# A change to a kernel

A Trainium2 kernel in raw Bass. Each change is traced through the code before it is run; then its result is given, and at the end why.

## The inputs

From the reference program:

~~~python
kernel_name = 'mk_cond_resid_d4_seqx_r2_c4d35f'
~~~

The reference program's inputs, by name, type and shape:

~~~text
x: float32 [16, 512, 512]
cond_1024: float32 [16, 512]
L0_cond_W1: float32 [512, 512]
L0_cond_b1: float32 [512]
L0_cond_W2: float32 [512, 512]
L0_cond_b2: float32 [512]
L1_cond_Wx: float32 [512, 512]
L1_cond_Wh: float32 [512, 512]
L1_cond_b: float32 [512]
L2_cond_W_f: float32 [512, 512]
L2_cond_b_f: float32 [512]
L2_cond_W_i: float32 [512, 512]
L2_cond_b_i: float32 [512]
L2_cond_W_h: float32 [512, 512]
L2_cond_b_h: float32 [512]
L3_cond_base_layer: float32 [512, 512]
L3_cond_w1: float32 [512, 512]
L3_cond_b1: float32 [512]
L3_cond_w2: float32 [512, 8192]
L3_cond_b2: float32 [8192]
L3_cond_ln_g: float32 [512]
L3_cond_ln_b: float32 [512]
~~~

## The kernel

This version passes the check below. Parts that the changes do not touch are left out, as marked.

~~~python
from contextlib import ExitStack
import concourse.bass as bass
from concourse import mybir
P = 128
B, T, D = 16, 512, 512
C = D // P
TS = 32
NBLK = T // TS
TOK = B * TS
RANK = 8
PADB = 32
PAIR = 2 * RANK
YR = 3 * PAIR
EPS2 = 1e-8
LN_EPS = 1e-5
PIECES = 8
PW = TOK // PIECES
OCT = 8
RING = 2
SEG = TS + 1
HALF = B // 2
NT = T // P
F32, F32R, F16, I32 = mybir.dt.float32, mybir.dt.float32r, mybir.dt.float16, mybir.dt.int32
ALU, ACT, AX = mybir.AluOpType, mybir.ActivationFunctionType, mybir.AxisListType
QUOTA = 6
GM = 3 * C
CARRIED = 10
GROUPS = [("x", 0), ("x", 1), ("x", 2), ("x", 3), ("f", 0), ("i", 0), ("f", 1), ("i", 1), ("c", 0), ("f", 2), ("i", 2), ("c", 1),
          ("f", 3), ("i", 3), ("c", 2), ("c", 3)]
LAST_GROUPS = GROUPS[C:]
ACT_WORK = {1: [("x2h", 0), ("x2h", 1)], 2: [("x2h", 2), ("x2h", 3)], 3: [("x", 0), ("g", 3)], 4: [("x", 1)], 6: [("x", 2)], 8: [("x", 3)],
            10: [("f", 0)], 12: [("i", 0)], 13: [("x1h", 0)], 14: [("f", 1)], 16: [("i", 1)], 17: [("x1h", 1)], 19: [("g", 0)], 20: [("f", 2)],
            21: [("x1h", 2)], 22: [("i", 2)], 23: [("g", 1)], 25: [("x1h", 3)], 26: [("f", 3)], 28: [("i", 3)], 29: [("g", 2)]}
DVE_EARLY = {0: [("r", 3, 6)], 2: [("k", 1, 0)], 4: [("k", 1, 1)], 5: [("k", 2, 0)], 6: [("k", 2, 1)], 7: [("k", 3, 0)], 8: [("k", 3, 1)],
             14: [("r", 0, 0)], 15: [("r", 0, 3)], 16: [("r", 0, 6)], 18: [("r", 1, 0)], 19: [("r", 1, 3)], 20: [("r", 1, 6)],
             22: [("k", 0, 0)], 24: [("r", 2, 0)], 25: [("r", 2, 2)], 26: [("r", 2, 5)], 28: [("k", 0, 1)], 30: [("r", 3, 0)], 31: [("r", 3, 3)]}
DVE_LATE = {0: [("r", 3, 7)], 1: [("n", 2)], 2: [("p", 1, 0)], 3: [("n", 3)], 4: [("p", 1, 1)], 5: [("p", 2, 0)], 6: [("p", 2, 1)],
# ... lines 38 to 42 left out
X_STEP, X_QUOTA = 9, 3
UNITS = {3 + (9 * u + 4) // 5: u for u in range(4 * C)}
ACT_FIRST = {}
for _step, _item in ([(2 + m, ("x1h1", m)) for m in range(C)] + [(7 + n, ("w", n)) for n in range(C)] + [(13 + 4 * m + 1, ("x", m)) for m in range(C)]
                     + [(15 + n, ("w", C + n)) for n in range(C)] + [(21 + n, ("w", 2 * C + n)) for n in range(C)]
                     + [(28 + m, ("x1h", m)) for m in range(C)]):
    ACT_FIRST.setdefault(_step, []).append(_item)
DVE_FIRST_EARLY = {m + 1: [("x11", m)] for m in range(C)}
DVE_FIRST_LATE = {3: [("hgT",)], 15: [("x1", 0)], 18: [("x1", 1)], 21: [("x1", 2)], 24: [("x1", 3)]}
for _g in range(C - 1):
    DVE_FIRST_LATE.setdefault(5 + (9 * (C * _g + C - 1) + 4) // 5, []).append(("l", _g))
SLOTS = B * C
def build(nc, a, out):
    with ExitStack() as ctx:
        def sb(name, shape, dt=F32):
            return ctx.enter_context(nc.sbuf_tensor(name, shape, dt))
        def ps(name, shape):
            return ctx.enter_context(nc.psum_tensor(name, shape, F32))
        def sem(name):
            return ctx.enter_context(nc.semaphore(name))
        x2_d, g_d, n_d = (nc.dram_tensor(s, [B, P, C, T], F32, kind="Internal").ap() for s in ("x2_d", "g_d", "n_d"))
        xa_d = nc.dram_tensor("xa_d", [RANK, B, D], F32, kind="Internal").ap()
        xb_d = nc.dram_tensor("xb_d", [B, RANK, D], F32, kind="Internal").ap()
        xs_d = nc.dram_tensor("xs_d", [2, B, RANK, D], F32, kind="Internal").ap()
# ... lines 67 to 70 left out
        hbuf = sb("hbuf", [P, RING * OCT, C, B])
# ... lines 72 to 74 left out
        with ExitStack() as early:
            late1, late2 = (early.enter_context(nc.sbuf_tensor(f"late{e}", [P, C, D], F32)) for e in (1, 2))
        x1hi, x1lo = sb("x1hi", [P, C, TOK], F32R), sb("x1lo", [P, C, TOK], F32R)
        with ExitStack() as early:
            stage1, stage2 = (early.enter_context(nc.sbuf_tensor(f"stage{e}", [P, C, D], F32)) for e in (1, 2))
        x2hi, x2lo = sb("x2hi", [P, C, TOK], F32R), sb("x2lo", [P, C, TOK], F32R)
        gates = sb("gates", [P, 6, TOK])
        fbuf, ibuf, rbuf = gates[:, 0:2], gates[:, 2:4], gates[:, 4:6]
        with ExitStack() as early:
            c2s = early.enter_context(nc.sbuf_tensor("c2s", [P, C, D], F32))
        gst = sb("gst", [P, C, B, SEG])
        nst = sb("nst", [P, 2, TOK])
        with ExitStack() as early:
            row = early.enter_context(nc.sbuf_tensor("row", [1, 3, D], F32))
            cent = early.enter_context(nc.sbuf_tensor("cent", [B, D], F32))
        pout = sb("pout", [P, C, B, SEG])
        hs = sb("hs", [P, C, 2, B], F16)
        pre0, pre = sb("pre0", [P, C, B]), sb("pre", [P, C, B])
        gate2, h0wh = sb("gate2", [P, C, B]), sb("h0wh", [P, C, B])
        bias4 = sb("bias4", [P, 4, C])
        sbx, bias = bias4[:, 0, :], {k: bias4[:, n + 1, :] for n, k in enumerate("fic")}
        whs = sb("whs", [P, 4])
        warm = sb("warm", [P, 1])
        xa = sb("xa", [P, C, B, PAIR], F32R)
        xag = [sb(f"xag{q}", [P, C, YR], F32R) for q in range(2)]
        xar = sb("xar", [P, D])
        aeT, hT, hgT = (sb(s, [P, C, PADB]) for s in ("aeT", "hT", "hgT"))
# ... lines 102 to 104 left out
        recb, aux, spare, konst = ps("recb", [P, TOK]), ps("aux", [P, TOK]), ps("spare", [P, TOK]), ps("konst", [P, TOK])
        bank = [ps(f"bank{i}", [P, TOK]) for i in range(4)]
        rec = recb[:, 0:C * 2 * B].rearrange("p (c a b) -> p c a b", c=C, a=2)
        turned = recb[:, 2 * P:3 * P]
        by_batch = turned.rearrange("p (c b) -> p c b", c=C)[:, :, 0:B]
        z, z3 = aux[:, 0:P], spare[:, 0:P]
        cols = aux[:, P:P + C * B].rearrange("p (c b) -> p c b", c=C)
        xat = aux[:].rearrange("p (c r b) -> p c r b", c=C, r=RANK)
        lrp = [aux, spare]
        pz = spare[:, 0:HALF * SEG]
        w1T, w2T, w1h, wx, wh = stage1[:], chunked(xw[1]), xt[2][:], xt[3][:], gates[:, 0:C]
        raw = xt[3][:]
        ring = [flat(stage2[:]), flat(stage1[:]), flat(gates[:, 0:C])]
        lr = [rbuf[:, e, :].rearrange("p (r d) -> p r d", r=RANK) for e in range(2)]
        crow = xar[0:B, :]
        ln_rows = xa[0:B].bitcast(F32).rearrange("p c b r -> p (c b r)")
# ... lines 121 to 134 left out
        d_raw = {"f": d_f, "i": d_i, "c": d_c}
        d_ring, d_lr = [sem(f"p_d_ring{e}") for e in range(3)], [sem(f"p_d_lr{e}") for e in range(2)]
        (s_id, s_one, s_cols, s_colsT, s_z, s_zc, s_v, s_sg, s_turn, s_turned, s_ln, s_ae, s_mx, s_amx, s_wh, s_wxh, s_wxl, s_w3h, s_w3l,
         s_hyp, s_lr, s_h0) = (
            sem("p_" + s) for s in ("s_id s_one s_cols s_colsT s_z s_zc s_v s_sg s_turn s_turned s_ln s_ae s_mx s_amx s_wh s_wxh s_wxl s_w3h s_w3l "
                                    "s_hyp s_lr s_h0").split())
        (s_x1, s_x1h, s_x1l, s_xp, s_xw, s_rec, s_pre0, s_pre, s_h, s_hs, s_x2, s_x2h, s_x2l, s_lowd, s_f, s_i, s_c, s_fs, s_is, s_gs, s_r, s_fr,
         s_in, s_g, s_n, s_zero, s_car, s_P, s_X) = (
            sem("r_" + s) for s in ("s_x1 s_x1h s_x1l s_xp s_xw s_rec s_pre0 s_pre s_h s_hs s_x2 s_x2h s_x2l s_lowd s_f s_i s_c s_fs s_is s_gs s_r s_fr "
                                    "s_in s_g s_n s_zero s_car s_P s_X").split())
        d_x, d_g, d_X = ([sem(f"r_d_{s}{m}") for m in range(C)] for s in ("x", "g", "X"))
        d_n = [sem(f"r_d_n{e}") for e in range(2)]
        d_xar, d_xb, d_xs, d_base, s_xat, s_xah, s_xal, s_xbh, s_xbl, s_b2, s_bh, s_bl = (
            sem("b_" + s) for s in "d_xar d_xb d_xs d_base s_xat s_xah s_xal s_xbh s_xbl s_b2 s_bh s_bl".split())
        d_e = {k: [sem(f"t_d_e{k}{q}") for q in range(2)] for k in "gnx"}
        d_t = {k: [[sem(f"t_d_{k}{q}{h}") for h in range(2)] for q in range(2)] for k in "gnx"}
        d_xbs, d_out = [sem(f"t_d_xbs{q}") for q in range(2)], [sem(f"t_d_out{t}") for t in range(NT)]
        (s_gc, s_nc, s_xc, s_one2, s_S, s_u, s_H, s_x3, s_x3h, s_x3l, s_xag, s_pm, s_yp, s_yh, s_yl, s_op, s_o) = (
            sem("t_" + s) for s in "s_gc s_nc s_xc s_one2 s_S s_u s_H s_x3 s_x3h s_x3l s_xag s_pm s_yp s_yh s_yl s_op s_o".split())
        made = {"x": s_xp, "f": s_f, "i": s_i, "c": s_c}
        def emptied(kind):
            return {"x": s_xw, "f": s_fs, "i": s_is, "c": s_n}[kind]
        def loaded(eng, kind, k):
# ... lines 158 to 172 left out
            def load_x(q, m):
                if q:
                    sp.wait_ge(d_x[m], 16 * q)
                if q >= 4:
                    sp.wait_ge(d_X[m], 16 * (q - 3))
                sp.dma_start(xt[q % 4][:, m, :], a["x"][q, m]).then_inc(d_x[m], 16)
            def columns(dst, b, m):
                return dst[:, :, m, b * TS:(b + 1) * TS].rearrange("b p t -> p b t")
            def spill_g(b, m):
                sp.wait_ge(s_g, C * b + m + 1)
                sp.dma_start(columns(g_d, b, m), gst[:, m, :, 1:SEG]).then_inc(d_g[m], 16)
            def spill_n(b, m):
                sp.wait_ge(s_n, C * b + m + 1)
                sp.dma_start(columns(n_d, b, m), nst[:, m % 2, :].rearrange("p (b t) -> p b t", t=TS)).then_inc(d_n[m % 2], 16)
            def spill_X(b, m):
                sp.wait_ge(s_X, C * b + m + 1)
                sp.dma_start(columns(x2_d, b, m), xt[b % 4][:, m, :].rearrange("p (b t) -> p b t", t=TS)).then_inc(d_X[m], 16)
            def unit(u):
                g, k = u // C, u % C
                if u == 1:
                    sp.wait_ge(s_z, 1)
                elif u == 2:
                    sp.wait_ge(s_wh, 8)
                    sp.wait_ge(s_z, 3)
                elif u >= 3:
                    sp.wait_ge(s_hyp, u - 2)
                sp.dma_start(ring[u % 3], a["w2"][k * P:(k + 1) * P, g * C * D:(g + 1) * C * D]).then_inc(d_ring[u % 3], 16)
            def gate_weight(n):
                if n:
                    sp.wait_ge(s_w3l, C * n)
                else:
                    sp.wait_ge(s_wxl, C)
                sp.dma_start(raw, a[("Wf", "Wi", "Wc")[n]]).then_inc((d_f, d_i, d_c)[n], 16)
            def factors_out(g):
                sp.wait_ge(s_lr, g + 1)
                for e in range(C):
                    src, d0 = lr[g % 2][e * PADB:e * PADB + B], (g % 2 * C + e) * (D // RANK)
                    dst = xa_d.rearrange("r b d -> b r d") if g < 2 else xb_d
                    sp.dma_start(dst[:, :, d0:d0 + D // RANK], src).then_inc(d_lr[g % 2], 16)
# ... lines 212 to 254 left out
            def leftovers(b):
                spill_n(b, 2)
                spill_n(b, 3)
                spill_g(b, 3)
                for m in range(1, C):
                    spill_X(b, m)
                    if m > 1 and b + 4 < NBLK:
                        load_x(b + 4, m - 1)
                if b + 4 < NBLK:
                    load_x(b + 4, C - 1)
            def within(b):
                spill_g(b, 0)
                spill_n(b, 0)
                spill_g(b, 1)
                spill_n(b, 1)
                spill_X(b, 0)
                spill_g(b, 2)
                if b + 4 < NBLK:
                    load_x(b + 4, 0)
# ... lines 274 to 317 left out
            def last_g(m):
                spill_g(last, m)
                sp.dma_start(gin[1][:, m, mid:T], gst[:, m, 1, 1:SEG]).then_inc(d_e["g"][1], 16)
            def last_n(m):
                spill_n(last, m)
                sp.dma_start(nin[1][:, m, mid:T], nst[:, m % 2, TS:2 * TS]).then_inc(d_e["n"][1], 16)
            def last_X(m):
                spill_X(last, m)
                sp.dma_start(xin[1][:, m, mid:T], xt[3][:, m, TS:2 * TS]).then_inc(d_e["x"][1], 16)
# ... lines 327 to 339 left out
            def load(kind, b, h):
                q, pair = b % 2, slice(2 * h, 2 * h + 2)
                sp.wait_ge({"g": s_S, "n": s_x3, "x": s_x3l}[kind], C * (b - 2) + 2 * h + 2)
                sp.dma_start(target[kind][q][:, pair, :], source[kind][b, :, pair, :]).then_inc(d_t[kind][q][h], 16)
            def load_factor(b):
                q = b % 2
                if b >= 2:
                    sp.wait_ge(s_op, NT * (b - 1))
                else:
                    sp.wait_ge(s_c, C * NBLK)
                for n, k in enumerate((0, 0, 1, 1, 0, 0)):
                    sp.dma_start(xbs[q][n * RANK:(n + 1) * RANK].bitcast(F32), xs_d[k, b]).then_inc(d_xbs[q], 16)
            def store(b, t):
                sp.wait_ge(s_o, NT * b + t + 1)
                sp.dma_start(out[b, t * P:(t + 1) * P, :], oout[:, t, :]).then_inc(d_out[t], 16)
# ... lines 355 to 380 left out
        def _(pe):
            def step(j, t):
                pe.wait_ge(s_hs, TS * j + t + 1)
                for k in range(C):
                    for m in range(C):
                        for w in (wh_hi, wh_lo):
                            last = nc.tensor.matmul(rec[:, m].rearrange("p a b -> p (a b)"), w[:, k, m * P:(m + 1) * P],
                                                    hs[:, k].rearrange("p a b -> p (a b)"),
                                                    start=(k == 0 and m == 0 and w is wh_hi), stop=(k == C - 1),
                                                    skip_group_check=True)
                last.then_inc(s_rec, 1)
            def bank_free(j, n):
                if n >= C and (GROUPS[n - C][0] != "x" or j + 1 < NBLK):
                    kind, m = GROUPS[n - C]
                    pe.wait_ge(emptied(kind), C * (j + 1 if kind == "x" else j - 1) + m + 1)
                elif j <= 1:
                    pe.wait_ge(s_xw, C * j + n + 1)
                else:
                    kind, m = GROUPS[3 * C + n % C]
                    pe.wait_ge(emptied(kind), C * (j - 2) + m + 1)
            def group_part(n, lo, hi, j):
                kind, m = GROUPS[n]
                b = j + 1 if kind == "x" else j - 1
                if lo == 0:
                    bank_free(j, n)
                    if kind == "x":
                        pe.wait_ge(s_x1h, C * (b + 1))
                        pe.wait_ge(s_x1l, C * (b + 1))
                    else:
                        pe.wait_ge(s_x2h, C * (b + 1))
                        pe.wait_ge(s_x2l, C * (b + 1))
                        if b == 0:
                            pe.wait_ge(s_w3l, 3 * C)
                whi, wlo = split[kind]
                ahi, alo = (x1hi, x1lo) if kind == "x" else (x2hi, x2lo)
                for e in range(lo, hi):
                    k, (w, act) = e // 3, ((whi, ahi), (wlo, ahi), (whi, alo))[e % 3]
                    last = nc.tensor.matmul(bank[n % C][:], w[:, k, m * P:(m + 1) * P], act[:, k, :], start=(e == 0), stop=(e == GM - 1))
                if hi == GM:
                    last.then_inc(made[kind], 1)
            def factor_piece(u):
                g, k = u // C, u % C
                pe.wait_ge(d_ring[u % 3], 16 * (u // 3 + 1))
                if u == 0:
                    pe.wait_ge(s_turned, 4)
                if k == 0 and g >= 2:
                    pe.wait_ge(s_lr, g - 1)
                for e in range(C):
                    last = nc.tensor.matmul(lrp[g % 2][e * PADB:(e + 1) * PADB, :], hgT[:, k, :], ring[u % 3][:, e * D:(e + 1) * D],
                                            start=(k == 0), stop=(k == C - 1), tile_position=(0, e * PADB))
                last.then_inc(s_hyp, 1)
            def dense(lhs, w, n, z):
                for c in range(C):
                    for e in range(C):
                        last = nc.tensor.matmul(z[e * PADB:(e + 1) * PADB, :], lhs[:, c, :], w[:, c, e * P:(e + 1) * P],
                                                start=(c == 0), stop=(c == C - 1 and n is None), tile_position=(0, e * PADB))
                for e in range(C if n is not None else 0):
                    last = nc.tensor.matmul(z[e * PADB:(e + 1) * PADB, :], ones[:], row[:, n, e * P:(e + 1) * P],
                                            start=False, stop=True, tile_position=(0, e * PADB))
                last.then_inc(s_z, 1)
            def turn(src, dst):
                nc.tensor.transpose(dst, src[:], ident[:]).then_inc(s_turn, 1)
# ... lines 443 to 480 left out
            pe.wait_ge(s_wh, 8)
            pe.wait_ge(s_turned, 3)
            at = 0
            for t in range(TS):
# ... lines 485 to 492 left out
            for j in range(1, NBLK):
                for t in range(TS):
                    step(j, t)
                    for n, lo in ((e // GM, e % GM) for e in range(t * QUOTA, (t + 1) * QUOTA)):
                        if GROUPS[n][0] != "x" or j + 1 < NBLK:
                            group_part(n, lo, lo + 1, j)
                    if j == NBLK - 1 and t == 2:
                        pe.wait_ge(d_xar, 16)
                        for c in range(C):
                            last = nc.tensor.transpose(xat[:, c].rearrange("p r b -> p (r b)"), xar[:, c * P:(c + 1) * P], ident[:])
                        last.then_inc(s_xat, 1)
            b = NBLK - 1
            for n, (kind, m) in enumerate(LAST_GROUPS):
                before, chunk = GROUPS[3 * C + n] if n < C else LAST_GROUPS[n - C]
                pe.wait_ge(emptied(before), C * (b - 1 if n < C else b) + chunk + 1)
                whi, wlo = split[kind]
                for k in range(C):
                    if n == 0:
                        pe.wait_ge(s_x2h, C * b + k + 1)
                    for w in (whi, wlo):
                        nc.tensor.matmul(bank[n % C][:], w[:, k, m * P:(m + 1) * P], x2hi[:, k, :], start=(k == 0 and w is whi), stop=False)
                if n == 0:
                    pe.wait_ge(s_x2l, C * b + C // 2)
                    pe.wait_ge(s_lowd, C // 2)
                for k in range(C):
                    last = nc.tensor.matmul(bank[n % C][:], whi[:, k, m * P:(m + 1) * P], x2lo[:, k, :], start=False, stop=(k == C - 1))
                last.then_inc(made[kind], 1)
            def chunk_products(b, m):
# ... lines 521 to 534 left out
                for t in range(NT):
                    if m == 0 and b:
                        pe.wait_ge(s_o, NT * (b - 1) + t + 1)
                    elif m == 0:
                        kind, chunk = LAST_GROUPS[2 * C + t]
                        pe.wait_ge(emptied(kind), C * (NBLK - 1) + chunk + 1)
                    tok = slice(t * P, (t + 1) * P)
                    for e, (x3, w) in enumerate(((x3hi, bhi), (x3lo, bhi), (x3hi, blo))):
                        last = nc.tensor.matmul(bank[t][:], x3[q][:, m, tok], w[:, m, :], start=(m == 0 and e == 0), stop=False)
                last.then_inc(s_pm, 1)
            for b in range(B):
# ... lines 546 to 549 left out
                for t in range(NT):
                    nc.tensor.matmul(bank[t][:], ys[b % 2][:, t * P:(t + 1) * P], xbs[b % 2], start=False, stop=True).then_inc(s_op, 1)
        @block.scalar
        def _(act):
            unscale = act.alloc_register("unscale")
            def tanh(j, t):
                o = (TS * j + t) // OCT
                act.wait_ge(s_pre, TS * j + t + 1)
                if t % OCT == 0 and o >= RING:
                    act.wait_ge(s_x2, o - RING + 1)
                nc.scalar.activation(hs[:, :, 0, :], pre[:], ACT.Tanh, scale=unscale).then_inc(s_h, 1)
                nc.scalar.activation(hbuf[:, t % (RING * OCT)], pre[:], ACT.Tanh, scale=unscale).then_inc(s_h, 1)
            def x1_high(q, m):
                act.wait_ge(s_x1, C * q + m + 1)
                if q:
                    act.wait_ge(s_xp, C * q)
                nc.scalar.copy(x1hi[:, m, :], xt[q % 4][:, m, :]).then_inc(s_x1h, 1)
            def input_products(q, m):
                act.wait_ge(s_xp, C * q + m + 1)
                nc.scalar.activation(xw[q % 2][:, :, m, :].rearrange("p t b -> p b t"), bank[m][:].rearrange("p (b t) -> p b t", t=TS),
                                     ACT.Identity, bias=sbx[:, m:m + 1], scale=whs[:, 2:3]).then_inc(s_xw, 1)
            def x2_high(b, m):
                act.wait_ge(s_x2, C * (b + 1))
                if b:
                    act.wait_ge(s_c, C * b)
                else:
                    act.wait_ge(s_hyp, C * C)
                    act.wait_ge(s_w3l, 3 * C)
                nc.scalar.copy(x2hi[:, m, :], xt[b % 4][:, m, :]).then_inc(s_x2h, 1)
            def gate(b, kind, m, n):
                act.wait_ge(made[kind], C * b + m + 1)
                if C * b + m >= 2:
                    act.wait_ge(s_g if kind == "f" else s_n, C * b + m - 1)
                nc.scalar.activation((fbuf if kind == "f" else ibuf)[:, m % 2, :], bank[n % C][:], ACT.Sigmoid,
                                     bias=bias[kind][:, m:m + 1]).then_inc(emptied(kind), 1)
            def forget_share(b, m):
                act.wait_ge(s_fr, C * b + m + 1)
                if b:
                    act.wait_ge(d_g[m], 16 * b)
                    act.wait_ge(s_P, 2 * (C * (b - 1) + m + 1))
                else:
                    act.wait_ge(s_zero, 2)
                nc.scalar.activation(gst[:, m, :, 1:SEG], fbuf[:, m % 2, :].rearrange("p (b t) -> p b t", t=TS), ACT.Copy, bias=EPS2).then_inc(s_g, 1)
            def weight_high(n):
                act.wait_ge(d_raw["fic"[n // C]], 16)
                nc.scalar.copy(split["fic"[n // C]][0][:, n % C, :], raw[:, n % C, :]).then_inc(s_w3h, 1)
            def base_high(c):
                act.wait_ge(s_b2, c + 1)
                nc.scalar.copy(bhi[:, c, :], braw[:, c, :]).then_inc(s_bh, 1)
# ... lines 599 to 631 left out
            for j in range(1, NBLK):
                for t in range(TS):
                    tanh(j, t)
                    for kind, m in ACT_WORK.get(t, []):
                        if kind == "x1h":
                            if j + 2 < NBLK:
                                x1_high(j + 2, m)
                            elif j + 1 == NBLK:
                                base_high(m)
                        elif kind == "x":
                            if j + 1 < NBLK:
                                input_products(j + 1, m)
                            elif m == 3:
                                act.wait_ge(s_xat, 1)
                                nc.scalar.copy(xa[:, :, :, 0:RANK], xat.rearrange("p c r b -> p c b r")).then_inc(s_xah, 1)
                            elif m == 2:
                                act.wait_ge(d_xb, 16)
                                nc.scalar.copy(xbh.bitcast(F32R), xbraw).then_inc(s_xbh, 1)
                        elif kind == "x2h":
# ... lines 651 to 657 left out
            def factor_groups(b):
                if b >= 2:
                    act.wait_ge(s_yp, b - 1)
                nc.scalar.copy(xag[b % 2][:].rearrange("p c (g r) -> p c g r", r=PAIR),
                               xa[:, :, b:b + 1, :].to_broadcast([P, C, 3, PAIR])).then_inc(s_xag, 1)
            def last_g(m):
                forget_share(NBLK - 1, m)
                act.wait_ge(s_g, C * (NBLK - 1) + m + 1)
                nc.scalar.copy(gin[0][:, m, T - TS:T], gst[:, m, 0, 1:SEG]).then_inc(s_gc, 1)
            def x3_high(k):
                b, m = k // C, k % C
                act.wait_ge(s_x3, k + 1)
                if b >= 2:
                    act.wait_ge(s_pm, k - 2 * C + 1)
                else:
                    act.wait_ge((s_f, s_i)[b], C * NBLK)
                nc.scalar.copy(x3hi[b % 2][:, m, :], xin[b % 2][:, m, :]).then_inc(s_x3h, 1)
            def y_high(b):
                act.wait_ge(s_yp, b + 1)
                if b >= 2:
                    act.wait_ge(s_op, NT * (b - 1))
                else:
                    act.wait_ge(s_c, C * NBLK)
                nc.scalar.copy(ys[b % 2], yp[b % 2][0:YR, :]).then_inc(s_yh, 1)
            def put_out(b, t):
                act.wait_ge(s_op, NT * b + t + 1)
                if b:
                    act.wait_ge(d_out[t], 16 * b)
                nc.scalar.copy(oout[:, t, :], bank[t][:]).then_inc(s_o, 1)
# ... lines 687 to 717 left out
        def _(pool):
            def x1_low(q, m):
                pool.wait_ge(s_x1h, C * q + m + 1)
                nc.gpsimd.tensor_tensor(x1lo[:, m, :], xt[q % 4][:, m, :], x1hi[:, m, :].bitcast(F32), ALU.subtract).then_inc(s_x1l, 1)
            def x2_low(b, m):
                pool.wait_ge(s_x2h, C * b + m + 1)
                nc.gpsimd.tensor_tensor(x2lo[:, m, :], xt[b % 4][:, m, :], x2hi[:, m, :].bitcast(F32), ALU.subtract).then_inc(s_x2l, 1)
            def add_h(j, s):
                pool.wait_ge(s_h, 2 * (TS * j + OCT * (s + 1)))
                if s == 0:
                    pool.wait_ge(s_x1l, C * (j + 1))
                xs = xt[j % 4][:].rearrange("p c (b t) -> p c b t", t=TS)[:, :, :, s * OCT:(s + 1) * OCT]
                r = s % RING * OCT
                nc.gpsimd.tensor_tensor(xs, xs, hbuf[:, r:r + OCT].rearrange("p t c b -> p c b t"), ALU.add).then_inc(s_x2, 1)
            def shares(b, m):
                pool.wait_ge(s_r, PIECES * (C * b + m + 1))
                nc.gpsimd.tensor_tensor(ibuf[:, m % 2, :], ibuf[:, m % 2, :], rbuf[:, m % 2, :], ALU.mult).then_inc(s_in, 1)
                nc.gpsimd.tensor_tensor(fbuf[:, m % 2, :], fbuf[:, m % 2, :], rbuf[:, m % 2, :], ALU.mult).then_inc(s_fr, 1)
            def add_P(b, m):
                pool.wait_ge(s_P, 2 * (C * b + m + 1))
                pool.wait_ge(s_x2l, C * (b + 1) if b + 1 < NBLK else C * b + C // 2)
                if b + 1 == NBLK:
                    pool.wait_ge(s_lowd, C // 2)
                xs = xt[b % 4][:, m, :].rearrange("p (b t) -> p b t", t=TS)
                nc.gpsimd.tensor_tensor(xs, xs, pout[:, m, :, 1:SEG], ALU.add).then_inc(s_X, 1)
            def weight_low(n):
                k = "fic"[n // C]
                pool.wait_ge(s_w3h, n + 1)
                nc.gpsimd.tensor_tensor(split[k][1][:, n % C, :], raw[:, n % C, :], split[k][0][:, n % C, :].bitcast(F32), ALU.subtract).then_inc(s_w3l, 1)
            nc.gpsimd.memset(ident[:], 0.0).then_inc(s_id, 1)
# ... lines 748 to 777 left out
                def low(m):
                    if j + 2 < NBLK:
                        x1_low(j + 2, m)
                    elif j + 1 == NBLK:
                        pool.wait_ge(s_bh, m + 1)
                        nc.gpsimd.tensor_tensor(blo[:, m, :], braw[:, m, :], bhi[:, m, :].bitcast(F32), ALU.subtract).then_inc(s_bl, 1)
# ... lines 784 to 795 left out
            def times_n(k):
                b, m = k // C, k % C
                loaded(pool, "n", k)
                pool.wait_ge(s_S, k + 1)
                nc.gpsimd.tensor_tensor(nin[b % 2][:, m, :], nin[b % 2][:, m, :], scan[k % 4], ALU.mult).then_inc(s_u, 1)
            def x3_low(k):
                b, m = k // C, k % C
                pool.wait_ge(s_x3h, k + 1)
                nc.gpsimd.tensor_tensor(x3lo[b % 2][:, m, :], xin[b % 2][:, m, :], x3hi[b % 2][:, m, :].bitcast(F32), ALU.subtract).then_inc(s_x3l, 1)
            def last_X(m):
                add_P(last, m)
                if m == 0:
                    pool.wait_ge(d_e["x"][0], 16)
                pool.wait_ge(s_X, C * last + m + 1)
                nc.gpsimd.tensor_copy(xin[0][:, m, T - TS:T], xt[3][:, m, 0:TS]).then_inc(s_xc, 1)
# ... lines 811 to 838 left out
        def _(dve):
            def x1_gated(q, m):
                dve.wait_ge(d_x[m], 16 * (q + 1))
                xs = xt[q % 4][:, m, :].rearrange("p (b t) -> p b t", t=TS)
                nc.vector.tensor_tensor(xs, xs, gate2[:, m, :].unsqueeze(2).to_broadcast([P, B, TS]), ALU.mult).then_inc(s_x1, 1)
            def gate_sum(b, m):
                dve.wait_ge(s_fs, C * b + m + 1)
                dve.wait_ge(s_is, C * b + m + 1)
                if C * b + m >= 2:
                    dve.wait_ge(s_in, C * b + m - 1)
                    dve.wait_ge(s_fr, C * b + m - 1)
                nc.vector.scalar_tensor_tensor(rbuf[:, m % 2, :], fbuf[:, m % 2, :], EPS2, ibuf[:, m % 2, :], ALU.add, ALU.add).then_inc(s_gs, 1)
            def recip(b, m, e, n=1):
                if e == 0:
                    dve.wait_ge(s_gs, C * b + m + 1)
                piece = rbuf[:, m % 2, e * PW:(e + n) * PW]
                nc.vector.reciprocal(piece, piece).then_inc(s_r, n)
            def new_info(b, m, n):
                dve.wait_ge(s_c, C * b + m + 1)
                dve.wait_ge(s_in, C * b + m + 1)
                if 2 * b + m // 2:
                    dve.wait_ge(d_n[m % 2], 16 * (2 * b + m // 2))
                if b == NBLK - 1 and m >= 2:
                    dve.wait_ge(d_e["n"][1], 64)
                nc.vector.scalar_tensor_tensor(nst[:, m % 2, :], bank[n % C][:], bias["c"][:, m:m + 1], ibuf[:, m % 2, :],
                                               ALU.add, ALU.mult).then_inc(s_n, 1)
            def carry(b, m, h):
                part = slice(h * HALF, (h + 1) * HALF)
                if C * b + m + h:
                    dve.wait_ge(s_P, 2 * (C * b + m) + h)
                src = pout[:, m, part, TS] if b else condT[:, m, part]
                nc.vector.tensor_copy(pz.rearrange("p (b t) -> p b t", t=SEG)[:, :, 0], src).then_inc(s_car, 1)
            def decay(b, m, h):
                part = slice(h * HALF, (h + 1) * HALF)
                dve.wait_ge(s_g, C * b + m + 1)
                dve.wait_ge(s_car, 2 * (C * b + m) + h + 1)
                if b and h == 0:
                    dve.wait_ge(s_X, C * (b - 1) + m + 1)
                dst, src = (s[:, m, part, :].rearrange("p b t -> p (b t)") for s in (pout, gst))
                nc.vector.tensor_tensor_scan(dst, src, pz, 0.0, ALU.mult, ALU.add).then_inc(s_P, 1)
            def work(j, t, item):
                kind, m = item[0], item[1]
                b = j - 2 if t < CARRIED else j - 1
                if kind == "x1":
                    if j + 2 < NBLK:
                        x1_gated(j + 2, m)
                    elif j + 1 == NBLK:
                        if m == 0:
                            dve.wait_ge(d_base, 16)
                        at = slice(m * P, (m + 1) * P)
                        nc.vector.scalar_tensor_tensor(braw[:, m, at], ident[:], 2.0, braw[:, m, at], ALU.mult, ALU.add).then_inc(s_b2, 1)
                elif b >= 0:
                    if kind == "s":
                        gate_sum(b, m)
                    elif kind == "r":
                        recip(b, m, item[2])
                    elif kind == "n":
                        new_info(b, m, GROUPS.index(("c", m)))
                    elif kind == "k":
                        carry(b, m, item[2])
                    else:
                        decay(b, m, item[2])
            def factors(g):
                dve.wait_ge(s_hyp, C * (g + 1))
                dve.wait_ge(d_c2, 16)
                if g >= 2:
                    dve.wait_ge(d_lr[g % 2], 16 * C)
                nc.vector.tensor_tensor(lr[g % 2], lrp[g % 2][:].rearrange("p (d r) -> p r d", r=RANK),
                                        c2s[:, g, :].rearrange("p (d r) -> p r d", r=RANK), ALU.add).then_inc(s_lr, 1)
            def first_work(item):
                if item[0] == "x11":
                    x1_gated(1, item[1])
                elif item[0] == "x1":
                    x1_gated(2, item[1])
                elif item[0] == "l":
                    factors(item[1])
                else:
                    dve.wait_ge(s_turn, 4)
                    nc.vector.tensor_copy(hgT[:].rearrange("p c b -> p (c b)"), z).then_inc(s_turned, 1)
            nc.vector.memset(hs[:], 0.0).then_inc(s_hs, 1)
            nc.vector.memset(aeT[:], 0.0)
            nc.vector.memset(konst[:], 1.0).then_inc(s_one2, 1)
            dve.wait_ge(d_cond, 32)
            nc.vector.tensor_reduce(stat[:, 0:1], crow, axis=AX.X, op=ALU.add).then_inc(s_ln, 1)
            dve.wait_ge(s_ln, 1)
            nc.vector.scalar_tensor_tensor(cent[:], stat[:, 0:1].to_broadcast([B, D]), -1.0 / D, crow, ALU.mult, ALU.add).then_inc(s_ln, 1)
            dve.wait_ge(s_ln, 3)
            nc.vector.tensor_scalar(stat[:, 2:3], stat[:, 1:2], 1.0 / D, LN_EPS, ALU.mult, ALU.add).then_inc(s_ln, 1)
            dve.wait_ge(s_ln, 5)
            nc.vector.reciprocal(stat[:, 0:1], stat[:, 3:4]).then_inc(s_ln, 1)
# ... lines 929 to 931 left out
            dve.wait_ge(s_ln, 7)
            nc.vector.tensor_tensor(ae[:], cent[:], lnb, ALU.add).then_inc(s_ae, 1)
            dve.wait_ge(s_sg, 1)
            nc.vector.tensor_tensor(hg[:], z, sg[:], ALU.mult).then_inc(s_v, 1)
            dve.wait_ge(s_turn, 1)
            nc.vector.tensor_copy(hT[:].rearrange("p c b -> p (c b)"), turned).then_inc(s_turned, 1)
            dve.wait_ge(s_turn, 2)
            nc.vector.tensor_scalar(gate2[:], by_batch, 2.0, None, ALU.add).then_inc(s_turned, 1)
            dve.wait_ge(s_turned, 2)
            for m in range(C):
                x1_gated(0, m)
            dve.wait_ge(s_cols, 1)
            nc.vector.tensor_copy(aeT[:, :, 0:B], cols).then_inc(s_colsT, 1)
            dve.wait_ge(d_wh, 16)
            nc.vector.tensor_reduce(whs[:, 0:1], wh, axis=AX.XY, op=ALU.max, apply_absolute_value=True).then_inc(s_mx, 1)
            for m in range(2, C):
                dve.wait_ge(s_x1h, m + 1)
                nc.vector.tensor_tensor(x1lo[:, m, :], xt[0][:, m, :], x1hi[:, m, :].bitcast(F32), ALU.subtract).then_inc(s_x1l, 1)
            dve.wait_ge(s_amx, 1)
            nc.vector.tensor_scalar(whs[:, 2:3].bitcast(I32), whs[:, 1:2].bitcast(I32), 0x7F800000, None, ALU.bitwise_and).then_inc(s_wh, 1)
            dve.wait_ge(s_wh, 1)
            nc.vector.tensor_scalar(whs[:, 0:1], whs[:, 2:3], 2.0 ** -100, 2.0 ** 120, ALU.max, ALU.min).then_inc(s_wh, 1)
            dve.wait_ge(s_wh, 2)
            nc.vector.tensor_scalar(whs[:, 3:4], whs[:, 0:1], 2.0 ** -14, None, ALU.mult).then_inc(s_wh, 1)
            nc.vector.tensor_scalar(whs[:, 1:2].bitcast(I32), whs[:, 0:1].bitcast(I32), -1, 254 << 23, ALU.mult, ALU.add).then_inc(s_wh, 1)
            dve.wait_ge(s_wh, 4)
            nc.vector.tensor_scalar(whs[:, 2:3], whs[:, 1:2], 2.0 ** 14, None, ALU.mult).then_inc(s_wh, 1)
            dve.wait_ge(s_wh, 5)
            nc.vector.tensor_scalar(wh_hi, wh, whs[:, 2:3], None, ALU.mult).then_inc(s_wh, 1)
            dve.wait_ge(s_wh, 6)
            nc.vector.scalar_tensor_tensor(wh_lo, wh, whs[:, 2:3], wh_hi, ALU.mult, ALU.subtract).then_inc(s_wh, 1)
            dve.wait_ge(s_z, 3)
            nc.vector.tensor_copy(zs[:], z).then_inc(s_zc, 1)
            dve.wait_ge(d_bias, 16)
            nc.vector.tensor_scalar(sbx, sbx, whs[:, 2:3], None, ALU.mult).then_inc(s_wh, 1)
            dve.wait_ge(s_turn, 3)
            nc.vector.tensor_scalar(h0wh[:], by_batch, whs[:, 2:3], None, ALU.mult).then_inc(s_turned, 1)
            dve.wait_ge(s_xw, C)
            dve.wait_ge(s_turned, 3)
            nc.vector.tensor_tensor(xw[0][:, 0], xw[0][:, 0], h0wh[:], ALU.add).then_inc(s_h0, 1)
            dve.wait_ge(s_h0, 1)
            for j in range(NBLK):
                for t in range(TS):
                    if t == 0:
                        dve.wait_ge(s_xw, C * (j + 1))
                    dve.wait_ge(s_rec, TS * j + t + 1)
                    nc.vector.tensor_tensor(pre0[:], rec[:, :, 0, :], xw[j % 2][:, t], ALU.add).then_inc(s_pre0, 1)
                    dve.wait_ge(s_pre0, TS * j + t + 1)
                    nc.vector.tensor_tensor(pre[:], rec[:, :, 1, :], pre0[:], ALU.add).then_inc(s_pre, 1)
                    if j == 0:
                        for item in DVE_FIRST_EARLY.get(t, []):
                            first_work(item)
                    else:
                        for item in DVE_EARLY.get(t, []):
                            work(j, t, item)
                    dve.wait_ge(s_h, 2 * (TS * j + t) + 2)
                    nc.vector.tensor_tensor(hs[:, :, 1, :], hbuf[:, t % (RING * OCT)], hs[:, :, 0, :], ALU.subtract).then_inc(s_hs, 1)
                    if j == 0:
                        for item in DVE_FIRST_LATE.get(t, []):
                            first_work(item)
                    else:
                        for item in DVE_LATE.get(t, []):
                            work(j, t, item)
                    if j == 1 and t == 2:
                        factors(C - 1)
                    if j == 1 and t == 10:
                        nc.vector.memset(pz, 0.0).then_inc(s_zero, 1)
                        for e in range(2):
                            dve.wait_ge(d_lr[e], 16 * C * 2)
                        nc.vector.memset(gst[:, :, :, 0], 0.0).then_inc(s_zero, 1)
                    if j == NBLK - 1 and t == 10:
                        dve.wait_ge(s_xbh, 1)
                        nc.vector.tensor_tensor(xbl.bitcast(F32R), xbraw, xbh, ALU.subtract).then_inc(s_xbl, 1)
                    if j == NBLK - 1 and t == 11:
                        dve.wait_ge(s_xah, 1)
                        nc.vector.tensor_tensor(xa[:, :, :, RANK:PAIR], xat.rearrange("p c r b -> p c b r"),
                                                xa[:, :, :, 0:RANK].bitcast(F32), ALU.subtract).then_inc(s_xal, 1)
            def suffix(k):
                b, m = k // C, k % C
                loaded(dve, "g", k)
                if k >= 4:
                    dve.wait_ge(s_u, k - 3)
                elif k == 0:
                    dve.wait_ge(s_one2, 1)
                    dve.wait_ge(s_rec, TS * NBLK)
                nc.vector.tensor_tensor_scan(scan[k % 4][:, ::-1], gin[b % 2][:, m, ::-1], konst[:], 1.0, ALU.mult, ALU.mult).then_inc(s_S, 1)
            def hidden(k):
                b, m = k // C, k % C
                dve.wait_ge(s_u, k + 1)
                nc.vector.tensor_tensor_scan(nin[b % 2][:, m, :], konst[:], nin[b % 2][:, m, :], 0.0, ALU.mult, ALU.add).then_inc(s_H, 1)
                loaded(dve, "x", k)
                dve.wait_ge(s_H, k + 1)
                nc.vector.tensor_tensor(xin[b % 2][:, m, :], xin[b % 2][:, m, :], nin[b % 2][:, m, :], ALU.add).then_inc(s_x3, 1)
            def y_low(b):
                dve.wait_ge(s_yh, b + 1)
                nc.vector.tensor_tensor(ys[b % 2][2 * PAIR:YR], yp[b % 2][2 * PAIR:YR, :], ys[b % 2][2 * PAIR:YR].bitcast(F32), ALU.subtract).then_inc(s_yl, 1)
            def shares_of(m):
                gate_sum(last, m)
                recip(last, m, 0, PIECES)
            def info(m):
                new_info(last, m, LAST_GROUPS.index(("c", m)))
                if m == 0:
                    dve.wait_ge(d_e["n"][0], 16)
                dve.wait_ge(s_n, C * last + m + 1)
                nc.vector.tensor_copy(nin[0][:, m, T - TS:T], nst[:, m % 2, 0:TS]).then_inc(s_nc, 1)
            def decays(m):
                for h in range(2):
                    carry(last, m, h)
                    decay(last, m, h)
            last = NBLK - 1
            for m in range(C // 2, C):
                dve.wait_ge(s_x2h, C * last + m + 1)
                nc.vector.tensor_tensor(x2lo[:, m, :], xt[3][:, m, :], x2hi[:, m, :].bitcast(F32), ALU.subtract).then_inc(s_lowd, 1)
            for t in range(CARRIED):
                for item in DVE_EARLY.get(t, []) + DVE_LATE.get(t, []):
                    work(NBLK, t, item)
            shares_of(0)
# ... lines 1049 to 1076 left out
def flat(view):
    return view.rearrange("p c d -> p (c d)")
def chunked(steps):
    return steps[:].rearrange("p t c b -> p (t c b)").rearrange("p (c d) -> p c d", c=C)
def kernel(**inputs):
# ... lines 1082 to 1085 left out
    def by_rows(w):
        return w.reshape(C, P, -1).transpose(1, 0, 2)
    def by_column(v):
        return v.reshape(C, P).transpose(1, 0)
# ... lines 1090 to 1107 left out
    for name, view in laid.items():
        v = _np.ascontiguousarray(view)
        arrays[f"in_{name}"] = v
        args[name] = nc.dram_tensor(f"in_{name}", v.shape, _mybir.dt.from_np(v.dtype), kind="ExternalInput").ap()
    out = nc.dram_tensor("out_0", (B, T, D), F32, kind="ExternalOutput").ap()
# ... lines 1113 to 1116 left out
~~~

## The check

Each version is built for the chip and then run in the instruction-level simulator with its race detector on. The run must end, and the outputs must be finite and agree with the reference within bounds. A version can fail by a data race, a semaphore race, a deadlock, NaN or inf, wrong values, a read of memory that it has not written, or a refusal by the build. The simulator fills memory that was never written with NaN and refuses most reads of bytes that still belong to an earlier tile. The race detector takes semaphore waits and drains, with what follows from them, as order. Queue order serves between TensorE's matmuls and transposes, except in the row-tile case below; on another engine it does not order a compute instruction's write after an earlier compute instruction's read, whatever the distance. It also counts as data races, when nothing orders them, two engines on one PSUM bank and 32-partition quadrant, reads included; two matmuls from different row tiles of one tiling mode into one bank and quadrant; and two Pool instructions in which different Q7 cores both read or both write the same 16 partitions, the cores being counted from each operand's start partition. A wait on an engine's compute instruction covers its earlier compute instructions. Most reads of SBUF or PSUM bytes last written under another tensor's name are refused, padding included.

## Change 1, to the kernel above

~~~diff
--- before.py
+++ after.py
@@ -47,8 +47,7 @@
                      + [(15 + n, ("w", C + n)) for n in range(C)] + [(21 + n, ("w", 2 * C + n)) for n in range(C)]
                      + [(28 + m, ("x1h", m)) for m in range(C)]):
     ACT_FIRST.setdefault(_step, []).append(_item)
-DVE_FIRST_EARLY = {m + 1: [("x11", m)] for m in range(C)}
-DVE_FIRST_LATE = {3: [("hgT",)], 15: [("x1", 0)], 18: [("x1", 1)], 21: [("x1", 2)], 24: [("x1", 3)]}
+DVE_FIRST_LATE = {1: [("x11", 0)], 2: [("x11", 1)], 3: [("hgT",), ("x11", 2)], 4: [("x11", 3)], 15: [("x1", 0)], 18: [("x1", 1)], 21: [("x1", 2)], 24: [("x1", 3)]}
 for _g in range(C - 1):
     DVE_FIRST_LATE.setdefault(5 + (9 * (C * _g + C - 1) + 4) // 5, []).append(("l", _g))
 SLOTS = B * C
@@ -89,8 +88,8 @@
             cent = early.enter_context(nc.sbuf_tensor("cent", [B, D], F32))
         pout = sb("pout", [P, C, B, SEG])
         hs = sb("hs", [P, C, 2, B], F16)
-        pre0, pre = sb("pre0", [P, C, B]), sb("pre", [P, C, B])
-        gate2, h0wh = sb("gate2", [P, C, B]), sb("h0wh", [P, C, B])
+        pre0, pre = sb("pre0", [P, C, B]), [sb(f"pre{e + 1}", [P, C, B]) for e in range(2)]
+        h0wh = sb("h0wh", [P, C, B])
         bias4 = sb("bias4", [P, 4, C])
         sbx, bias = bias4[:, 0, :], {k: bias4[:, n + 1, :] for n, k in enumerate("fic")}
         whs = sb("whs", [P, 4])
@@ -111,6 +110,8 @@
         cols = aux[:, P:P + C * B].rearrange("p (c b) -> p c b", c=C)
         xat = aux[:].rearrange("p (c r b) -> p c r b", c=C, r=RANK)
         lrp = [aux, spare]
+        hps, gate2 = (konst[:, e * C * B:(e + 1) * C * B].rearrange("p (c b) -> p c b", c=C) for e in range(2))
+        fps = aux[:]
         pz = spare[:, 0:HALF * SEG]
         w1T, w2T, w1h, wx, wh = stage1[:], chunked(xw[1]), xt[2][:], xt[3][:], gates[:, 0:C]
         raw = xt[3][:]
@@ -138,9 +139,9 @@
          s_hyp, s_lr, s_h0) = (
             sem("p_" + s) for s in ("s_id s_one s_cols s_colsT s_z s_zc s_v s_sg s_turn s_turned s_ln s_ae s_mx s_amx s_wh s_wxh s_wxl s_w3h s_w3l "
                                     "s_hyp s_lr s_h0").split())
-        (s_x1, s_x1h, s_x1l, s_xp, s_xw, s_rec, s_pre0, s_pre, s_h, s_hs, s_x2, s_x2h, s_x2l, s_lowd, s_f, s_i, s_c, s_fs, s_is, s_gs, s_r, s_fr,
+        (s_x1, s_x1h, s_x1l, s_xp, s_xw, s_rec, s_pre0, s_pre, s_h, s_hb, s_hs, s_x2, s_x2h, s_x2l, s_lowd, s_f, s_i, s_c, s_fs, s_is, s_gs, s_r, s_fr,
          s_in, s_g, s_n, s_zero, s_car, s_P, s_X) = (
-            sem("r_" + s) for s in ("s_x1 s_x1h s_x1l s_xp s_xw s_rec s_pre0 s_pre s_h s_hs s_x2 s_x2h s_x2l s_lowd s_f s_i s_c s_fs s_is s_gs s_r s_fr "
+            sem("r_" + s) for s in ("s_x1 s_x1h s_x1l s_xp s_xw s_rec s_pre0 s_pre s_h s_hb s_hs s_x2 s_x2h s_x2l s_lowd s_f s_i s_c s_fs s_is s_gs s_r s_fr "
                                     "s_in s_g s_n s_zero s_car s_P s_X").split())
         d_x, d_g, d_X = ([sem(f"r_d_{s}{m}") for m in range(C)] for s in ("x", "g", "X"))
         d_n = [sem(f"r_d_n{e}") for e in range(2)]
@@ -498,6 +499,7 @@
                             group_part(n, lo, lo + 1, j)
                     if j == NBLK - 1 and t == 2:
                         pe.wait_ge(d_xar, 16)
+                        pe.wait_ge(s_gs, C * (j - 1))
                         for c in range(C):
                             last = nc.tensor.transpose(xat[:, c].rearrange("p r b -> p (r b)"), xar[:, c * P:(c + 1) * P], ident[:])
                         last.then_inc(s_xat, 1)
@@ -555,10 +557,11 @@
             def tanh(j, t):
                 o = (TS * j + t) // OCT
                 act.wait_ge(s_pre, TS * j + t + 1)
+                nc.scalar.activation(hs[:, :, 0, :], pre[t % 2][:], ACT.Tanh, scale=unscale).then_inc(s_h, 1)
+                nc.scalar.activation(hps, pre[t % 2][:], ACT.Tanh, scale=unscale).then_inc(s_h, 1)
                 if t % OCT == 0 and o >= RING:
                     act.wait_ge(s_x2, o - RING + 1)
-                nc.scalar.activation(hs[:, :, 0, :], pre[:], ACT.Tanh, scale=unscale).then_inc(s_h, 1)
-                nc.scalar.activation(hbuf[:, t % (RING * OCT)], pre[:], ACT.Tanh, scale=unscale).then_inc(s_h, 1)
+                nc.scalar.activation(hbuf[:, t % (RING * OCT)], pre[t % 2][:], ACT.Tanh, scale=unscale).then_inc(s_hb, 1)
             def x1_high(q, m):
                 act.wait_ge(s_x1, C * q + m + 1)
                 if q:
@@ -580,8 +583,14 @@
                 act.wait_ge(made[kind], C * b + m + 1)
                 if C * b + m >= 2:
                     act.wait_ge(s_g if kind == "f" else s_n, C * b + m - 1)
-                nc.scalar.activation((fbuf if kind == "f" else ibuf)[:, m % 2, :], bank[n % C][:], ACT.Sigmoid,
-                                     bias=bias[kind][:, m:m + 1]).then_inc(emptied(kind), 1)
+                if kind == "i":
+                    nc.scalar.activation(ibuf[:, m % 2, :], bank[n % C][:], ACT.Sigmoid, bias=bias["i"][:, m:m + 1]).then_inc(s_is, 1)
+                else:
+                    nc.scalar.activation(fbuf[:, m % 2, :], bank[n % C][:], ACT.Sigmoid, bias=bias["f"][:, m:m + 1])
+                    act.wait_ge(s_gs, C * b + m) if C * b + m else act.wait_ge(s_lr, C)
+                    if b == NBLK - 2 and m == 0:
+                        act.wait_ge(s_xal, 1)
+                    nc.scalar.activation(fps, bank[n % C][:], ACT.Sigmoid, bias=bias["f"][:, m:m + 1]).then_inc(s_fs, 1)
             def forget_share(b, m):
                 act.wait_ge(s_fr, C * b + m + 1)
                 if b:
@@ -641,7 +650,7 @@
                         elif kind == "x":
                             if j + 1 < NBLK:
                                 input_products(j + 1, m)
-                            elif m == 3:
+                            elif m == 0:
                                 act.wait_ge(s_xat, 1)
                                 nc.scalar.copy(xa[:, :, :, 0:RANK], xat.rearrange("p c r b -> p c b r")).then_inc(s_xah, 1)
                             elif m == 2:
@@ -723,7 +732,7 @@
                 pool.wait_ge(s_x2h, C * b + m + 1)
                 nc.gpsimd.tensor_tensor(x2lo[:, m, :], xt[b % 4][:, m, :], x2hi[:, m, :].bitcast(F32), ALU.subtract).then_inc(s_x2l, 1)
             def add_h(j, s):
-                pool.wait_ge(s_h, 2 * (TS * j + OCT * (s + 1)))
+                pool.wait_ge(s_hb, TS * j + OCT * (s + 1))
                 if s == 0:
                     pool.wait_ge(s_x1l, C * (j + 1))
                 xs = xt[j % 4][:].rearrange("p c (b t) -> p c b t", t=TS)[:, :, :, s * OCT:(s + 1) * OCT]
@@ -847,7 +856,7 @@
                 if C * b + m >= 2:
                     dve.wait_ge(s_in, C * b + m - 1)
                     dve.wait_ge(s_fr, C * b + m - 1)
-                nc.vector.scalar_tensor_tensor(rbuf[:, m % 2, :], fbuf[:, m % 2, :], EPS2, ibuf[:, m % 2, :], ALU.add, ALU.add).then_inc(s_gs, 1)
+                nc.vector.scalar_tensor_tensor(rbuf[:, m % 2, :], fps, EPS2, ibuf[:, m % 2, :], ALU.add, ALU.add).then_inc(s_gs, 1)
             def recip(b, m, e, n=1):
                 if e == 0:
                     dve.wait_ge(s_gs, C * b + m + 1)
@@ -917,7 +926,6 @@
                     nc.vector.tensor_copy(hgT[:].rearrange("p c b -> p (c b)"), z).then_inc(s_turned, 1)
             nc.vector.memset(hs[:], 0.0).then_inc(s_hs, 1)
             nc.vector.memset(aeT[:], 0.0)
-            nc.vector.memset(konst[:], 1.0).then_inc(s_one2, 1)
             dve.wait_ge(d_cond, 32)
             nc.vector.tensor_reduce(stat[:, 0:1], crow, axis=AX.X, op=ALU.add).then_inc(s_ln, 1)
             dve.wait_ge(s_ln, 1)
@@ -936,7 +944,7 @@
             dve.wait_ge(s_turn, 1)
             nc.vector.tensor_copy(hT[:].rearrange("p c b -> p (c b)"), turned).then_inc(s_turned, 1)
             dve.wait_ge(s_turn, 2)
-            nc.vector.tensor_scalar(gate2[:], by_batch, 2.0, None, ALU.add).then_inc(s_turned, 1)
+            nc.vector.tensor_scalar(gate2, by_batch, 2.0, None, ALU.add).then_inc(s_turned, 1)
             dve.wait_ge(s_turned, 2)
             for m in range(C):
                 x1_gated(0, m)
@@ -977,15 +985,12 @@
                     dve.wait_ge(s_rec, TS * j + t + 1)
                     nc.vector.tensor_tensor(pre0[:], rec[:, :, 0, :], xw[j % 2][:, t], ALU.add).then_inc(s_pre0, 1)
                     dve.wait_ge(s_pre0, TS * j + t + 1)
-                    nc.vector.tensor_tensor(pre[:], rec[:, :, 1, :], pre0[:], ALU.add).then_inc(s_pre, 1)
-                    if j == 0:
-                        for item in DVE_FIRST_EARLY.get(t, []):
-                            first_work(item)
-                    else:
+                    nc.vector.tensor_tensor(pre[t % 2][:], rec[:, :, 1, :], pre0[:], ALU.add).then_inc(s_pre, 1)
+                    if j:
                         for item in DVE_EARLY.get(t, []):
                             work(j, t, item)
                     dve.wait_ge(s_h, 2 * (TS * j + t) + 2)
-                    nc.vector.tensor_tensor(hs[:, :, 1, :], hbuf[:, t % (RING * OCT)], hs[:, :, 0, :], ALU.subtract).then_inc(s_hs, 1)
+                    nc.vector.tensor_tensor(hs[:, :, 1, :], hps, hs[:, :, 0, :], ALU.subtract).then_inc(s_hs, 1)
                     if j == 0:
                         for item in DVE_FIRST_LATE.get(t, []):
                             first_work(item)
@@ -999,10 +1004,10 @@
                         for e in range(2):
                             dve.wait_ge(d_lr[e], 16 * C * 2)
                         nc.vector.memset(gst[:, :, :, 0], 0.0).then_inc(s_zero, 1)
-                    if j == NBLK - 1 and t == 10:
+                    if j == NBLK - 1 and t == 11:
                         dve.wait_ge(s_xbh, 1)
                         nc.vector.tensor_tensor(xbl.bitcast(F32R), xbraw, xbh, ALU.subtract).then_inc(s_xbl, 1)
-                    if j == NBLK - 1 and t == 11:
+                    if j == NBLK - 1 and t == 9:
                         dve.wait_ge(s_xah, 1)
                         nc.vector.tensor_tensor(xa[:, :, :, RANK:PAIR], xat.rearrange("p c r b -> p c b r"),
                                                 xa[:, :, :, 0:RANK].bitcast(F32), ALU.subtract).then_inc(s_xal, 1)
@@ -1039,6 +1044,8 @@
                     carry(last, m, h)
                     decay(last, m, h)
             last = NBLK - 1
+            dve.wait_ge(s_hs, TS * NBLK + 1)
+            nc.vector.memset(konst[:], 1.0).then_inc(s_one2, 1)
             for m in range(C // 2, C):
                 dve.wait_ge(s_x2h, C * last + m + 1)
                 nc.vector.tensor_tensor(x2lo[:, m, :], xt[3][:, m, :], x2hi[:, m, :].bitcast(F32), ALU.subtract).then_inc(s_lowd, 1)
~~~

### Trace

1. Hunks in order.
- Schedule: `x11` items move from DVE_FIRST_EARLY to DVE_FIRST_LATE, steps 1 to 4.
- Allocation: `pre` becomes two SBUF tensors, and `gate2` leaves SBUF.
- Views: `hps` and `gate2` are konst columns 0:64 and 64:128; `fps` is the aux bank.
- New semaphore `s_hb`.
- PE: `s_gs` wait before the xat transposes.
- tanh: writes hs, hps, then hbuf, the last counting `s_hb`.
- gate: "f" writes fbuf, then fps, with waits on `s_gs`, `s_lr`, `s_xal`.
- ACT: the xat copy moves from item x3 (t=8) to x0 (t=3).
- Pool: `add_h` waits `s_hb`.
- DVE: `gate_sum` reads fps; `hs[1]` reads hps; xal moves to t=9 and xbl to t=11; the konst memset moves to the tail.

2. Schedule and names. DVE_FIRST_LATE's setdefault steps are 5+31//5=11, 5+67//5=18, 5+103//5=25; step 18 appends to the existing list. `x1h1` for m runs on ACT at step 2+m, and `x1_gated(1,m)` runs at DVE step m+1, an earlier step for every m=0..3. No cycle arises.
   Names pre0, pre1, pre2 are distinct, and the SBUF sum is unchanged (one [P,C,B] removed, one added).

3. Is `pre[t % 2]` overwritten while ACT still reads it for hbuf? DVE writes it again at t+2. Before that, at t+1, it passed `dve.wait_ge(s_h, 2*(TS*j+t+1)+2)`. Those increments are on ACT compute instructions queued after hbuf(t), and a wait on a compute instruction covers earlier compute instructions of that engine. TS=32 is even, so parity carries from t=31 to t=0 of the next j. That wait closes it.

4. Is hps overwritten before DVE reads it? ACT writes hps(t+1) after `act.wait_ge(s_pre, TS*j+t+2)`-th count, and that DVE add is queued after the hs subtract of t. The read waits for both s_h increments of its step: t=0 needs 2, last needs 1024. ACT gives exactly two per step, since hbuf now counts on s_hb. Ordered both ways.

5. The konst bank holds both hps (ACT write) and gate2 (DVE read). The Trainium skill's PSUM page says disjoint columns of one bank and quadrant still collide. Can `x1_gated` run beside the hps write? For j=0, x11 and x1 items are all in FIRST_LATE, after the s_h wait; the next hps write needs the next s_pre, behind them on DVE. For j≥1, DVE_EARLY is printed whole and holds only "r" and "k". "r" touches rbuf; "k" reads pout or condT and writes pz in spare. So x1 items are late too. `x1_gated(0,m)` and the gate2 write come before any s_pre. The bank is never shared in time.

6. hbuf. ACT's write waits `s_x2 >= o-RING+1` at octet starts, as the earlier order did. `add_h(j,s)` waits s_hb = 32j+8(s+1): 8 for the first, 512 for the last, one count per step. DVE no longer reads hbuf, so the Pool edge is enough. Waiting after the hps write delays hbuf and what is queued behind it on ACT, not that step's hs and hps; the s_x2 wanted belongs to two octets back, whose s_hb increments are all queued ahead of this wait. No deadlock.

7. fps in aux, first trip: gate("f",0), b=0, at j=1 t=10. Earlier aux users are lrp groups 0 and 2. `act.wait_ge(s_lr, C)` needs 4, met by factors(3) at j=1 t=2; factors(2) and its PE pieces precede. z and cols were read long before on DVE.
   Middle: gate f(b,m) waits s_gs ≥ 4b+m, the read of the previous fps. gate_sum waits s_fs, which sits on the fps write and so covers fbuf too; Pool's fbuf read follows via s_r. `emptied("f")` is the same s_fs, after both bank reads, so PE cannot refill the bank early.

8. Does the new s_gs wait deadlock? f1 is at ACT t=14 and needs gate_sum 0. DVE's ("r",0,0) is EARLY at 14, so gate_sum 0 is no later than LATE 13; tanh(14)'s s_pre follows it. r1 at 18 puts gate_sum 1 before f2 at 20; r2 at 24 before f3 at 26; r3 at 30 before the next f0. Their inputs i0..i3 are at 12, 16, 22, 28, each ahead. The exact "s" entries are left out, but the printed recips give the latest place of each.

9. The xat passage at j=15. PE at t=2 waits s_gs ≥ 4*14=56: every sum through b=13, finished in j=14 before its r3 at t=30. So the fps writes and reads before it are done. ACT copies xat at t=3, after s_xat, which PE issued before step(15,3). DVE reads xat at t=9 after s_xah. The next fps write is b=14=NBLK-2, m=0 at t=10, and waits `s_xal`, counted at DVE t=9. All three engines are ordered on aux. xbl at t=11 still waits s_xbh from t=6; where xbraw lies is left out.

10. Tail konst. The memset follows `s_hs >= 513`: one memset plus 512 subtracts, exactly reached. It covers the hps and gate2 reads, and the earlier s_h wait covers ACT's last hps write. `suffix(0)` waits s_one2 = 1. The removed early memset had s_one2 as its only counter, and the printed readers of konst as ones are only suffix and hidden, in the tail.

11. Tail aux. The final gates wait s_gs 60 to 63. f1 also already needs s_g ≥ 60, and f2 needs s_g ≥ 61. With LAST_GROUPS ordering f0,i0,f1,i1, shares_of(0) can run before f1, so no cycle shows; the ACT order itself is left out. If yp lies in aux, its first matmul must follow gate_sum(15,3). The printed m=0 waits reach s_n=64, after that sum on DVE, but chunk_products is partly left out, so whether yp comes first is unseen. This stays an open point.

12. Operand legality. hs subtract, gate_sum and x1_gated each take one PSUM tensor input. ACT writes fp32 to hps and fps, a 4-byte dtype as PSUM requires. gate2 is written fp32 by DVE from recb. Nothing on Pool touches these PSUM views: add_h uses hbuf, shares uses fbuf.

13. Weighing. No printed line gives a fault. The riskiest new access is gate2 beside hps in konst, closed by x11 moving behind `dve.wait_ge(s_h, ...)` and by DVE_EARLY lacking x1. The main remaining doubt is the unseen tail use of aux. The forecast is a pass.

Verdict before the run: it passes the check (chance of passing: 80 in 100).

### Result

The version passed the check. It also gave the right result on a Trainium2 chip.

## Why change 1 passed

A near version failed with a data race:

~~~text
PsumBankConflict: PSUM bank conflict (core 0): Activation WRITE(konst) and the earlier DVE READ(konst) both use PSUM bank 3, partitions 0-31, and nothing orders them: the earlier instruction is DVE instruction #36 and engine Activation is only synchronized with DVE instructions through #35.
Prior Instruction I-28446 : DVE TensorTensor wait:S[r_d_x0]>=32 out=[dt.float32@xt1_set:[[2048, 128], [1, 512]]] in=[dt.float32@xt1_set:[[2048, 128], [1, 512]], dt.float32@konst_set+64:[[512, 128], [1, 16], [0, 32]]] op=AluOpType.mult  update:S[r_s_x1]++1
[cut]
~~~

From that version to this one:

~~~diff
--- before.py
+++ after.py
@@ -48,6 +48,5 @@
                      + [(28 + m, ("x1h", m)) for m in range(C)]):
     ACT_FIRST.setdefault(_step, []).append(_item)
-DVE_FIRST_EARLY = {m + 1: [("x11", m)] for m in range(C)}
-DVE_FIRST_LATE = {3: [("hgT",)], 15: [("x1", 0)], 18: [("x1", 1)], 21: [("x1", 2)], 24: [("x1", 3)]}
+DVE_FIRST_LATE = {1: [("x11", 0)], 2: [("x11", 1)], 3: [("hgT",), ("x11", 2)], 4: [("x11", 3)], 15: [("x1", 0)], 18: [("x1", 1)], 21: [("x1", 2)], 24: [("x1", 3)]}
 for _g in range(C - 1):
     DVE_FIRST_LATE.setdefault(5 + (9 * (C * _g + C - 1) + 4) // 5, []).append(("l", _g))
@@ -988,8 +987,5 @@
                     dve.wait_ge(s_pre0, TS * j + t + 1)
                     nc.vector.tensor_tensor(pre[t % 2][:], rec[:, :, 1, :], pre0[:], ALU.add).then_inc(s_pre, 1)
-                    if j == 0:
-                        for item in DVE_FIRST_EARLY.get(t, []):
-                            first_work(item)
-                    else:
+                    if j:
                         for item in DVE_EARLY.get(t, []):
                             work(j, t, item)
@@ -1049,4 +1045,5 @@
                     decay(last, m, h)
             last = NBLK - 1
+            dve.wait_ge(s_hs, TS * NBLK + 1)
             nc.vector.memset(konst[:], 1.0).then_inc(s_one2, 1)
             for m in range(C // 2, C):
~~~

The place most easily broken is the `konst` bank, which now holds both `hps` (written by ACT in every `tanh`) and `gate2` (read by DVE in `x1_gated`). Their columns are disjoint, but the Trainium skill's PSUM page says two engines on one bank and quadrant collide even so, and the checker counts this as a data race.

The protection is placement. In block j = 0 the `x11` items, at t = 1 to 4, now sit only in `DVE_FIRST_LATE`, after `dve.wait_ge(s_h, 2 * (TS * j + t) + 2)`, so that step's `hps` write is done. The next `hps` write waits for the next `s_pre`, which DVE issues behind those reads. `DVE_EARLY` holds only "r" and "k" items.

The near version ran `x11` from `DVE_FIRST_EARLY`, between the `s_pre` increment and the `s_h` wait. Its message shows DVE instruction #36 reading `konst_set+64` with `wait:S[r_d_x0]>=32`, which is `x1_gated(1, 0)`. ACT was synchronized with DVE only through #35, likely the `pre` add of t=1, so its `konst` write, likely that step's `hps`, was unordered with #36. The diff also adds `dve.wait_ge(s_hs, TS * NBLK + 1)` before the tail `konst` memset; that wait orders the memset after DVE's own reads of the bank and is not what this message reports. The simulator pass alone would not settle the chip; the stated right result on a Trainium2 chip is separate evidence for that run.

The trace in hindsight. The forecast was right. Step 5 decided it: it asked whether `gate2` reads could run beside the `hps` write, and closed it with the `s_h` wait before the late items and the next `s_pre` behind them. The near version's message confirms that this was the danger.



Step 8 inferred the left-out "s" entries from the printed recips, which give the latest place that each can have. Step 11 left open the order of tail users of aux, because `chunk_products` and the ACT tail are left out; the pass shows no fault there in this run. Step 9 left open where `xbraw` lies, and the pass likewise shows no conflict. Step 10's `s_hs` wait of 513 recounts as one memset plus 512 subtracts.

To carry over. When two small buffers of different engines move into one PSUM bank, check every access of each between the increment that releases one engine and the wait that collects it, even where their columns are disjoint.
